# Mamba selective scan and top-2 expert layer, each with post layernorm

A Trainium2 kernel in Tile, and a series of changes to it. Each change is traced through the code, then its result is given.

The kernel splits four sequences of 1024 rows into eight units of 512 rows; each unit runs a projection, convolution and softplus, 16 scan steps, an output projection with layernorm, then eight experts and a second layernorm. Every piece of work after the constant set-up is first added to a `Plan` as an op with its engine, modelled cost, reads, writes and a `place`. `Plan.order()` simulates the engines and returns one list, in which an op appears only after its dependencies and only when each tag it needs has a free slot and, `mm` aside, the right turn. The list is then issued under `tc.manual_schedule`; each `Buf` makes its tile at the first call, and Tile adds the semaphores and slot waits. Scan sums for one unit gather in the single PSUM tile `y`, while `mm` gives four rotating banks for all other matmuls.

## The reference

~~~python
import numpy as np
import jax
import jax.numpy as jnp
def _softmax(x, axis=-1):
    return jax.nn.softmax(x, axis=axis)
def _gelu(x):
    return jax.nn.gelu(x, approximate=True)
def _silu(x):
    return jax.nn.silu(x)
def _sigmoid(x):
    return jax.nn.sigmoid(x)
def _layernorm(x, axis=-1, eps=1e-05):
    m = jnp.mean(x, axis=axis, keepdims=True)
    v = jnp.var(x, axis=axis, keepdims=True)
    return (x - m) / jnp.sqrt(v + eps)
def _scatter_add(tgt, idx, src, axis=0):
    return tgt.at[idx].add(src)
def _segment_sum(src, seg, n):
    return jax.ops.segment_sum(src, seg, n)
kernel_name = 'mk_seq_postln_d1_jaxref_r8_698a29'
def setup_inputs(seed: int=0):
    np.random.seed(seed)
    _w = jnp.asarray
    def _L0_attn_setup():
        import jax, jax.numpy as jnp
        import numpy as np
        B, L = (4, 256)
        D_MODEL, D_INNER, D_STATE, DT_RANK, D_CONV = (128, 256, 16, 64, 4)
        key = jax.random.key(seed)
        ks = jax.random.split(key, 10)
        s = lambda k, shape, sc: jax.random.normal(k, shape, dtype=jnp.float32) * sc
        return {'x': s(ks[0], (B, L, D_MODEL), 1.0), 'W_in': s(ks[1], (2 * D_INNER, D_MODEL), D_MODEL ** (-0.5)), 'conv_w': s(ks[2], (D_INNER, D_CONV), D_CONV ** (-0.5)), 'conv_b': s(ks[3], (D_INNER,), 0.02), 'A_log': jnp.log(jnp.arange(1, D_STATE + 1, dtype=jnp.float32)), 'D': jnp.ones((D_INNER,), dtype=jnp.float32), 'W_x': s(ks[4], (DT_RANK + 2 * D_STATE, D_INNER), D_INNER ** (-0.5)), 'W_dt': s(ks[5], (D_INNER, DT_RANK), DT_RANK ** (-0.5)), 'b_dt': s(ks[6], (D_INNER,), 0.02) - 4.0, 'W_out': s(ks[7], (D_MODEL, D_INNER), D_INNER ** (-0.5))}
    _L0_attn_in = _L0_attn_setup()
    def _L0_ffn_setup():
        import jax, jax.numpy as jnp
        import numpy as np
        E = 8
        K = 2
        D = 128
        P = 512
        key = jax.random.key(seed)
        ks = jax.random.split(key, 8)
        s = lambda fan_in: 1.0 / np.sqrt(fan_in)
        x = jax.random.normal(ks[0], (2, 256, D), dtype=jnp.float32)
        W1 = jax.random.normal(ks[1], (E, D, P), dtype=jnp.float32) * s(D)
        b1 = jax.random.normal(ks[2], (E, P), dtype=jnp.float32) * 0.01
        W2 = jax.random.normal(ks[3], (E, P, D), dtype=jnp.float32) * s(P)
        b2 = jax.random.normal(ks[4], (E, D), dtype=jnp.float32) * 0.01
        Wr = jax.random.normal(ks[5], (D, E), dtype=jnp.float32) * s(D)
        br = jax.random.normal(ks[6], (E,), dtype=jnp.float32) * 0.01
        return {'x': x, 'W1': W1, 'b1': b1, 'W2': W2, 'b2': b2, 'Wr': Wr, 'br': br}
    _L0_ffn_in = _L0_ffn_setup()
    _d = {'L0_attn_x': _L0_attn_in['x'], 'L0_attn_W_in': _L0_attn_in['W_in'], 'L0_attn_conv_w': _L0_attn_in['conv_w'], 'L0_attn_conv_b': _L0_attn_in['conv_b'], 'L0_attn_A_log': _L0_attn_in['A_log'], 'L0_attn_D': _L0_attn_in['D'], 'L0_attn_W_x': _L0_attn_in['W_x'], 'L0_attn_W_dt': _L0_attn_in['W_dt'], 'L0_attn_b_dt': _L0_attn_in['b_dt'], 'L0_attn_W_out': _L0_attn_in['W_out'], 'L0_ffn_W1': _L0_ffn_in['W1'], 'L0_ffn_b1': _L0_ffn_in['b1'], 'L0_ffn_W2': _L0_ffn_in['W2'], 'L0_ffn_b2': _L0_ffn_in['b2'], 'L0_ffn_Wr': _L0_ffn_in['Wr'], 'L0_ffn_br': _L0_ffn_in['br']}
    _x0 = _d['L0_attn_x']
    _d['L0_attn_x'] = jax.random.normal(jax.random.fold_in(jax.random.key(seed), 1), (4, 1024, 128), dtype=_x0.dtype)
    del _x0
    return _d
def reference(L0_attn_x, L0_attn_W_in, L0_attn_conv_w, L0_attn_conv_b, L0_attn_A_log, L0_attn_D, L0_attn_W_x, L0_attn_W_dt, L0_attn_b_dt, L0_attn_W_out, L0_ffn_W1, L0_ffn_b1, L0_ffn_W2, L0_ffn_b2, L0_ffn_Wr, L0_ffn_br):
    def _L0_attn_ref(x, W_in, conv_w, conv_b, A_log, D, W_x, W_dt, b_dt, W_out):
        import jax, jax.numpy as jnp
        import numpy as np
        B, L = (4, 256)
        D_MODEL, D_INNER, D_STATE, DT_RANK, D_CONV = (128, 256, 16, 64, 4)
        Bb, Ll, _ = x.shape
        xz = x @ W_in.T
        xr, z = jnp.split(xz, 2, axis=-1)
        xc = jax.lax.conv_general_dilated(xr.transpose(0, 2, 1), conv_w[:, None, :], window_strides=(1,), padding=[(D_CONV - 1, 0)], dimension_numbers=('NCH', 'OIH', 'NCH'), feature_group_count=D_INNER) + conv_b[None, :, None]
        xs = jax.nn.silu(xc.transpose(0, 2, 1))
        x_dbl = xs @ W_x.T
        dt_r, b_sel, c_sel = jnp.split(x_dbl, [DT_RANK, DT_RANK + D_STATE], axis=-1)
        dt = jax.nn.softplus(dt_r @ W_dt.T + b_dt)
        a_diag = -jnp.exp(A_log)
        def step(h, inp):
            dt_t, b_t, c_t, x_t = inp
            a_bar = jnp.exp(dt_t[:, :, None] * a_diag)
            h = a_bar * h + (dt_t * x_t)[:, :, None] * b_t[:, None, :]
            y = jnp.einsum('bds,bs->bd', h, c_t) + D * x_t
            return (h, y)
        h0 = jnp.zeros((Bb, D_INNER, D_STATE), dtype=x.dtype)
        _, ys = jax.lax.scan(step, h0, (dt.transpose(1, 0, 2), b_sel.transpose(1, 0, 2), c_sel.transpose(1, 0, 2), xs.transpose(1, 0, 2)))
        y = ys.transpose(1, 0, 2)
        return y * jax.nn.silu(z) @ W_out.T
    def _L0_ffn_ref(x, W1, b1, W2, b2, Wr, br):
        import jax, jax.numpy as jnp
        import numpy as np
        E = 8
        K = 2
        D = 128
        P = 512
        B, S, _ = x.shape
        xf = x.reshape(B * S, D)
        scores = xf @ Wr + br
        _, top_idx = jax.lax.top_k(scores, K)
        mask = jax.nn.one_hot(top_idx, E, dtype=scores.dtype).sum(-2) > 0
        router_weights = jax.nn.softmax(jnp.where(mask, scores, -jnp.inf), axis=-1)
        h = jax.nn.gelu(jnp.einsum('td,edp->etp', xf, W1) + b1[:, None, :])
        y = jnp.einsum('etp,epd->etd', h, W2) + b2[:, None, :]
        out = jnp.einsum('te,etd->td', router_weights, y)
        return out.reshape(B, S, D)
    x = L0_attn_x
    x = _layernorm(x + _L0_attn_ref(x, L0_attn_W_in, L0_attn_conv_w, L0_attn_conv_b, L0_attn_A_log, L0_attn_D, L0_attn_W_x, L0_attn_W_dt, L0_attn_b_dt, L0_attn_W_out), axis=-1)
    x = _layernorm(x + _L0_ffn_ref(x, L0_ffn_W1, L0_ffn_b1, L0_ffn_W2, L0_ffn_b2, L0_ffn_Wr, L0_ffn_br), axis=-1)
    return x
_drawn_inputs = setup_inputs
def setup_inputs(seed=0):
    import zlib
    import numpy as np
    out = dict(_drawn_inputs(seed))
    spreads = {'L0_attn_D': (1.0, 0.2)}
    factors = {'L0_attn_b_dt': 64.0,
     'L0_ffn_b1': 8.0,
     'L0_ffn_b2': 8.0,
     'L0_attn_W_x': 8.0,
     'L0_attn_W_dt': 8.0,
     'L0_attn_A_log': 8.0}
    for name, (base, spread) in spreads.items():
        noise = np.random.default_rng([zlib.crc32(name.encode()), seed]).standard_normal(out[name].shape)
        drawn = base * np.exp(spread * noise) if base else spread * noise
        out[name] = jnp.asarray(drawn.astype(out[name].dtype))
    for name, factor in factors.items():
        out[name] = (out[name] * factor).astype(out[name].dtype)
    return out
~~~

## The kernel

This version passes the check below.

~~~python
from contextlib import ExitStack
import concourse.bass as bass
import concourse.tile as tile
from concourse import mybir
from concourse._compat import with_exitstack
from concourse.masks import make_identity
F32 = mybir.dt.float32
AF = mybir.ActivationFunctionType
ALU = mybir.AluOpType
AX = mybir.AxisListType
P = 128
T = 512
NTC = T // P
EPS = 1e-5
TOPK = 2
LOG1P_K = 0.00523269410982686
LOG1P = [
    (1.0093576908111572, 1.1060622930526733),
    (-0.08225175738334656, 3.2574684619903564),
    (-1.42473566532135, 2.70210337638855),
    (-2.3216865062713623, 0.43240681290626526),
]
class Buf:
    def __init__(self, plan, tag, make):
        self.plan, self.tag, self.make = plan, tag, make
        self.tile, self.left, self.writers, self.readers = None, 0, {}, {}
        self.turn, self.taken = None, False
    def __call__(self):
        if self.tile is None:
            self.tile = self.make()
        return self.tile
class Plan:
    HOP = {"PE": 0.3, "DVE": 0.12, "ACT": 0.15, "POOL": 0.15}
    def __init__(self):
        self.ops, self.room, self.place = [], {}, 0.0
        self.turn = {}
    def buf(self, tag, count, make):
        if tag is not None:
            self.room[tag] = count
        return Buf(self, tag, make)
    @staticmethod
    def _clash(table, key):
        for k, ops in table.items():
            if key is None or k is None or k == key:
                yield from ops
    def add(self, engine, cost, run, reads=(), writes=(), table=None, lag=0.0, place=None):
        op = {
            "n": len(self.ops), "engine": engine, "cost": cost, "run": run, "table": table,
            "lag": lag, "place": self.place if place is None else place, "deps": {}, "takes": [],
            "uses": [],
        }
        norm = lambda xs: [x if isinstance(x, tuple) else (x, None) for x in xs]
        reads, writes = norm(reads), norm(writes)
        for b, k in reads:
            for d in self._clash(b.writers, k):
                op["deps"][d["n"]] = True
        for b, k in writes:
            if b.tag is not None and b not in op["takes"]:
                op["takes"].append(b)
                if b.turn is None:
                    b.turn = self.turn[b.tag] = self.turn.get(b.tag, -1) + 1
            for d in self._clash(b.writers, k):
                op["deps"].setdefault(d["n"], d["engine"] != engine)
            for d in self._clash(b.readers, k):
                op["deps"].setdefault(d["n"], d["engine"] != engine)
        for b, k in writes:
            if k is None:
                b.writers, b.readers = {None: [op]}, {}
            else:
                b.writers[k] = [op]
                b.readers[k] = []
        for b, k in reads:
            b.readers.setdefault(k, []).append(op)
        for b in {id(b): b for b, _ in reads + writes}.values():
            if b.tag is not None:
                b.left += 1
                op["uses"].append(b)
        self.ops.append(op)
    def order(self, near=0.3, switch=1.28, loth=0.5, ahead=24.0, free_tags=("mm",)):
        free, now_table, slots = {}, {}, {}
        for tag, count in self.room.items():
            slots[tag] = [0.0] * count
        end, last_use = {}, {}
        waits = [len(op["deps"]) for op in self.ops]
        after = [[] for _ in self.ops]
        for op in self.ops:
            for d in op["deps"]:
                after[d].append(op)
        ready = [op for op in self.ops if not op["deps"]]
        done, turns = [], dict.fromkeys(self.room, 0)
        left = sorted(self.ops, key=lambda op: -op["place"])
        while ready:
            best = None
            while "start" in left[-1]:
                left.pop()
            limit = left[-1]["place"] + ahead
            by_engine = {}
            for op in ready:
                t = 0.0 if op["place"] <= limit else float("inf")
                for d in op["deps"]:
                    p = self.ops[d]
                    hop = 0.0 if p["engine"] == op["engine"] else self.HOP.get(p["engine"], 0.1)
                    t = max(t, end[d] + hop)
                for b in op["takes"]:
                    if b.taken:
                        continue
                    t = max(t, min(slots[b.tag], default=float("inf")))
                    if b.tag not in free_tags and b.turn != turns[b.tag]:
                        t = float("inf")
                if t == float("inf"):
                    continue
                e = op["engine"]
                t = max(t, free.get(e, 0.0))
                s = t
                if op["table"] is not None and now_table.get(e) not in op["table"]:
                    s = t + loth
                by_engine.setdefault(e, []).append((s, t, op))
            for e, c in by_engine.items():
                first = min(s for s, _, _ in c)
                s, t, op = min(
                    (x for x in c if x[0] <= first + near), key=lambda x: (x[2]["place"], x[2]["n"])
                )
                if best is None or (t, op["n"]) < best[:2]:
                    best = (t, op["n"], op)
            assert best is not None, "the plan is stuck"
            t, n, op = best
            e = op["engine"]
            if op["table"] is not None and now_table.get(e) not in op["table"]:
                now_table[e] = op["table"][0]
                t += switch
            op["start"] = t
            free[e] = t + op["cost"]
            end[n] = t + op["cost"] + op["lag"]
            for b in op["takes"]:
                if not b.taken:
                    b.taken = True
                    slots[b.tag].remove(min(slots[b.tag]))
                    turns[b.tag] += 1
            for b in op["uses"]:
                b.left -= 1
                last_use[id(b)] = max(last_use.get(id(b), 0.0), end[n])
                if b.left == 0:
                    slots[b.tag].append(last_use[id(b)] + 0.1)
            ready.remove(op)
            done.append(op)
            for q in after[n]:
                waits[q["n"]] -= 1
                if waits[q["n"]] == 0:
                    ready.append(q)
        assert len(done) == len(self.ops)
        self.span = max(end.values())
        return done
    def issue(self, order):
        for op in order:
            for b in op["uses"]:
                b.left += 1
        for op in order:
            op["run"]()
            for b in op["uses"]:
                b.left -= 1
                if b.left == 0:
                    b.tile = None
@with_exitstack
def tile_mamba_moe_postln(
    ctx: ExitStack,
    tc: tile.TileContext,
    x: bass.AP,
    w_in_t: bass.AP,
    conv_w: bass.AP,
    conv_b: bass.AP,
    a_log: bass.AP,
    d_skip: bass.AP,
    w_x_t: bass.AP,
    w_dt_t: bass.AP,
    b_dt: bass.AP,
    w_out_t: bass.AP,
    w1: bass.AP,
    b1: bass.AP,
    w2: bass.AP,
    b2: bass.AP,
    wr: bass.AP,
    br: bass.AP,
    out: bass.AP,
):
    nc = tc.nc
    B, L, DM = x.shape
    DI = conv_w.shape[0]
    KC = conv_w.shape[1]
    NS = a_log.shape[0]
    RK = w_dt_t.shape[0]
    NX = RK + 2 * NS
    E, _, PF = w1.shape
    NDC = DI // P
    NPC = PF // P
    NH = L // T
    NU = B * NH
    TP = T + KC - 1
    const = ctx.enter_context(tc.tile_pool(name="const", bufs=1))
    io = ctx.enter_context(tc.tile_pool(name="io", bufs=2))
    seq = ctx.enter_context(tc.tile_pool(name="seq", bufs=2))
    tmp = ctx.enter_context(tc.tile_pool(name="tmp", bufs=1))
    small = ctx.enter_context(tc.tile_pool(name="small", bufs=2))
    scan = ctx.enter_context(tc.tile_pool(name="scan", bufs=2))
    dram = ctx.enter_context(tc.tile_pool(name="dram", bufs=2, space=bass.MemoryType.DRAM))
    ps_y = ctx.enter_context(tc.tile_pool(name="ps_y", bufs=1, space=bass.MemoryType.PSUM))
    ps_u = ctx.enter_context(tc.tile_pool(name="ps_u", bufs=1, space=bass.MemoryType.PSUM))
    ps_m = ctx.enter_context(tc.tile_pool(name="ps_m", bufs=4, space=bass.MemoryType.PSUM))
    ident = const.tile([P, P], F32, name="ident")
    make_identity(nc, ident)
    w_in_sb = const.tile([P, 2 * DI], F32, name="w_in_sb")
    nc.sync.dma_start(out=w_in_sb, in_=w_in_t)
    conv_w_sb = const.tile([P, NDC, KC], F32, name="conv_w_sb")
    nc.sync.dma_start(out=conv_w_sb, in_=conv_w.rearrange("(c p) k -> p c k", p=P))
    vecs = const.tile([P, 3, NDC], F32, name="vecs")
    for j, v in enumerate((conv_b, d_skip, b_dt)):
        nc.sync.dma_start(out=vecs[:, j, :], in_=v.rearrange("(c p) -> p c", p=P))
    w_x_sb = const.tile([P, NDC, NX], F32, name="w_x_sb")
    nc.sync.dma_start(out=w_x_sb, in_=w_x_t.rearrange("(c p) n -> p c n", p=P))
    w_dt_sb = const.tile([RK, DI], F32, name="w_dt_sb")
    nc.sync.dma_start(out=w_dt_sb, in_=w_dt_t)
    nega = const.tile([P, NS], F32, name="nega")
    nc.sync.dma_start(out=nega, in_=a_log.partition_broadcast(P))
    nc.scalar.activation(nega, nega, AF.Exp)
    nc.vector.tensor_scalar_mul(nega, nega, -1.0)
    w_out_sb = const.tile([P, NDC, DM], F32, name="w_out_sb")
    nc.gpsimd.dma_start(out=w_out_sb, in_=w_out_t.rearrange("(c p) m -> p c m", p=P))
    wr_sb = const.tile([P, E], F32, name="wr_sb")
    nc.gpsimd.dma_start(out=wr_sb, in_=wr)
    br_sb = const.tile([P, E], F32, name="br_sb")
    nc.gpsimd.dma_start(out=br_sb, in_=br.partition_broadcast(P))
    b1_sb = const.tile([P, E, NPC], F32, name="b1_sb")
    nc.gpsimd.dma_start(out=b1_sb, in_=b1)
    w1_sb = const.tile([P, E, PF], F32, name="w1_sb")
    nc.gpsimd.dma_start(out=w1_sb, in_=w1.rearrange("e d f -> d e f"))
    w2_sb = const.tile([P, E, NPC, DM], F32, name="w2_sb")
    nc.gpsimd.dma_start(out=w2_sb, in_=w2.rearrange("e (c p) d -> p e c d", p=P))
    b2_sb = const.tile([NTC * E, NTC, DM], F32, name="b2_sb")
    nc.gpsimd.memset(b2_sb, 0.0)
    for c in range(NTC):
        nc.gpsimd.dma_start(out=b2_sb[c * E : (c + 1) * E, c, :], in_=b2)
    eps = const.tile([P, 1], F32, name="eps")
    nc.gpsimd.memset(eps, EPS)
    shift = const.tile([P, len(LOG1P)], F32, name="shift")
    for j, (b, _) in enumerate(LOG1P):
        nc.gpsimd.memset(shift[:, j : j + 1], b)
    skip_sb = const.tile([P, NDC, P], F32, name="skip_sb")
    for c in range(NDC):
        nc.vector.tensor_scalar_mul(skip_sb[:, c, :], ident, vecs[:, 1, c : c + 1])
    before = const.tile([P, E, E], F32, name="before")
    nc.gpsimd.memset(before, 1.0)
    nc.gpsimd.affine_select(
        out=before,
        in_=before,
        pattern=[[1, E], [-1, E]],
        compare_op=ALU.is_gt,
        fill=0.0,
        base=0,
        channel_multiplier=0,
    )
    plan = Plan()
    def sb(pool, shape, tag, bufs, name):
        return plan.buf(tag, bufs, lambda: pool.tile(shape, F32, tag=tag, name=name, bufs=bufs))
    def psum(name):
        return plan.buf("mm", 4, lambda: ps_m.tile([P, T], F32, tag="mm", name=name))
    def dve(cols, run, reads, writes, psum=False):
        plan.add("DVE", 0.2 + cols * 1.0e-3, run, reads, writes)
    def act(cols, run, reads, writes, table=None, place=None):
        plan.add("ACT", 0.22 + cols * 0.92e-3, run, reads, writes, table=table, place=place)
    def pe(cost, run, reads, writes, place=None):
        plan.add("PE", cost, run, reads, writes, place=place)
    def rows(i):
        b, half = divmod(i, NH)
        return b, slice(half * T, (half + 1) * T)
    EXP, GELU, SILU, SQRT = ("exp",), ("gelu",), ("silu",), ("sqrt",)
    def load_x(i, st):
        b, r = rows(i)
        st["x"] = t = sb(io, [P, NTC, DM], "x", 3, f"x_{i}")
        plan.add(
            "SP",
            1.0,
            lambda: nc.sync.dma_start(
                out=t(), in_=x[b, r, :].rearrange("(c p) d -> p c d", p=P)
            ),
            (),
            [t],
            lag=2.5,
        )
    def transposed(src, name):
        pt = psum(f"pt_{name}")
        def run():
            for c in range(NTC):
                nc.tensor.transpose(pt()[:, c * P : (c + 1) * P], src()[:, c, :], ident)
        pe(0.5, run, [src], [pt])
        t = sb(io, [P, T], "tr", 2, f"tr_{name}")
        act(T, lambda: nc.scalar.copy(t(), pt()), [pt], [t])
        return t
    def layernorm(dst, src, name):
        stats = sb(small, [P, NTC, 6], "stats", 2, f"stats_{name}")
        mv = sb(small, [P, NTC, 2], "mv", 2, f"mv_{name}")
        rstd = sb(small, [P, 2, NTC], "rstd", 2, f"rstd_{name}")
        def moments():
            for c in range(NTC):
                nc.vector.bn_stats(stats()[:, c, :], src()[:, c, :])
            for c in range(NTC):
                nc.vector.bn_aggr(mv()[:, c, :], stats()[:, c, :])
        plan.add("DVE", 1.7, moments, [src], [stats, mv])
        act(
            0,
            lambda: nc.scalar.activation(rstd()[:, 0, :], mv()[:, :, 1], AF.Sqrt, bias=eps),
            [mv],
            [rstd],
            SQRT,
        )
        def invert():
            nc.vector.reciprocal(rstd()[:, 0, :], rstd()[:, 0, :])
            nc.vector.scalar_tensor_tensor(
                rstd()[:, 1, :], mv()[:, :, 0], -1.0, rstd()[:, 0, :], op0=ALU.mult, op1=ALU.mult
            )
        plan.add("DVE", 0.35, invert, [mv, rstd], [rstd])
        def normalize():
            for c in range(NTC):
                nc.scalar.activation(
                    dst()[:, c, :],
                    src()[:, c, :],
                    AF.Identity,
                    bias=rstd()[:, 1, c : c + 1],
                    scale=rstd()[:, 0, c : c + 1],
                )
        plan.add("ACT", 1.36, normalize, [src, rstd], [dst])
    last_xr = {}
    def project(i, st):
        half = i % NH
        xt = transposed(st["x"], f"x{i}")
        xr = sb(seq, [P, NDC, TP], "xr", 2, f"xr_{i}")
        if half == 0:
            plan.add(
                "POOL", 0.15, lambda: nc.gpsimd.memset(xr()[:, :, : KC - 1], 0.0), (), [(xr, "pad")]
            )
        else:
            prev = last_xr[i - 1]
            act(
                0,
                lambda: nc.scalar.copy(xr()[:, :, : KC - 1], prev()[:, :, T:]),
                [prev],
                [(xr, "pad")],
            )
        last_xr[i] = xr
        pps = [psum(f"pxr_{i}_{c}") for c in range(NDC)]
        for c in range(NDC):
            pp = pps[c]
            def mm(c=c, pp=pp):
                nc.tensor.matmul(
                    pp(), w_in_sb[:, c * P : (c + 1) * P], xt(), start=True, stop=True
                )
            pe(0.86, mm, [xt], [pp])
            def cp(c=c, pp=pp):
                nc.scalar.copy(xr()[:, c, KC - 1 :], pp())
            act(T, cp, [pp], [(xr, c)])
        cv = sb(tmp, [P, NDC, T], "cv", 1, f"cv_{i}")
        for c in range(NDC):
            for k in range(KC):
                def tap(c=c, k=k):
                    if k == 0:
                        nc.vector.tensor_scalar_mul(
                            cv()[:, c, :], xr()[:, c, 0:T], conv_w_sb[:, c, 0:1]
                        )
                    else:
                        nc.vector.scalar_tensor_tensor(
                            cv()[:, c, :],
                            xr()[:, c, k : k + T],
                            conv_w_sb[:, c, k : k + 1],
                            cv()[:, c, :],
                            op0=ALU.mult,
                            op1=ALU.add,
                        )
                dve(T, tap, [(xr, c), (xr, "pad")] + [(cv, c)] * (k > 0), [(cv, c)])
        zs = sb(seq, [P, NTC, DI], "zs", 2, f"zs_{i}")
        xs = sb(seq, [P, NDC, T], "xs", 2, f"xs_{i}")
        for c in range(NDC):
            def fxs(c=c):
                nc.scalar.activation(
                    xs()[:, c, :], cv()[:, c, :], AF.Silu, bias=vecs[:, 0, c : c + 1]
                )
            act(T, fxs, [(cv, c)], [(xs, c)], SILU)
        for h in range(NTC // 2):
            pp = psum(f"pz_{i}_{h}")
            def mm(h=h, pp=pp):
                for k in range(2):
                    c = 2 * h + k
                    nc.tensor.matmul(
                        pp()[:, k * DI : (k + 1) * DI],
                        xt()[:, c * P : (c + 1) * P],
                        w_in_sb[:, DI:],
                        start=True,
                        stop=True,
                    )
            pe(0.88, mm, [xt], [pp])
            def fzs(h=h, pp=pp):
                nc.scalar.activation(
                    zs()[:, 2 * h : 2 * h + 2, :].rearrange("p c d -> p (c d)"), pp(), AF.Silu
                )
            act(T, fzs, [pp], [(zs, h)], SILU)
        st["zs"], st["xs"] = zs, xs
    def select(i, st):
        xs = st["xs"]
        px = psum(f"px_{i}")
        def mm():
            for c in range(NDC):
                nc.tensor.matmul(
                    px()[:NX, :], w_x_sb[:, c, :], xs()[:, c, :], start=(c == 0), stop=(c == NDC - 1)
                )
        pe(1.75, mm, [xs], [px])
        xd = sb(io, [NX, T], "xd", 2, f"xd_{i}")
        act(T, lambda: nc.scalar.copy(xd(), px()[:NX, :]), [px], [xd])
        bcd = plan.buf(
            "bcd", 2, lambda: dram.tile([2, NS, T], F32, tag="bcd", name=f"bcd_{i}")
        )
        plan.add(
            "SP",
            0.3,
            lambda: nc.sync.dma_start(
                out=bcd().rearrange("k s t -> (k s) t"), in_=xd()[RK:NX, :]
            ),
            [xd],
            [bcd],
            lag=2.2,
        )
        dt = sb(seq, [P, NDC, T], "dt", 2, f"dt_{i}")
        ex = sb(tmp, [P, NDC, T], "ex", 1, f"ex_{i}")
        for c in range(NDC):
            pd = psum(f"pd_{i}_{c}")
            def mm(c=c, pd=pd):
                nc.tensor.matmul(
                    pd(), w_dt_sb[:, c * P : (c + 1) * P], xd()[:RK, :], start=True, stop=True
                )
            pe(0.88, mm, [xd], [pd])
            def parts(c=c, pd=pd):
                nc.scalar.activation(ex()[:, c, :], pd(), AF.Abs, bias=vecs[:, 2, c : c + 1])
                nc.scalar.activation(dt()[:, c, :], pd(), AF.Relu, bias=vecs[:, 2, c : c + 1])
            plan.add("ACT", 1.4, parts, [pd], [(ex, c), (dt, c)])
        act(
            2 * T,
            lambda: nc.scalar.activation(ex(), ex(), AF.Exp, scale=-1.0),
            [ex],
            [ex],
            EXP,
        )
        st["bcd"], st["dt"], st["ex"] = bcd, dt, ex
    def softplus(i, st, at):
        dt, ex, xs = st["dt"], st["ex"], st["xs"]
        q = sb(tmp, [P, NDC, T], "cv", 1, f"q_{i}")
        for j, (_, g) in enumerate(LOG1P):
            plan.place = at + j * 0.5
            sq = sb(tmp, [P, NDC, T], "sq", 2, f"sq_{i}_{j}")
            act(
                2 * T,
                lambda j=j, sq=sq: nc.scalar.activation(
                    sq(), ex(), AF.Square, bias=shift[:, j : j + 1]
                ),
                [ex],
                [sq],
            )
            dve(
                2 * T,
                lambda j=j, g=g, sq=sq: nc.vector.scalar_tensor_tensor(
                    q(), sq(), g, q() if j else ex(), op0=ALU.add, op1=ALU.mult
                ),
                [sq, q if j else ex],
                [q],
            )
        dve(
            2 * T,
            lambda: nc.vector.scalar_tensor_tensor(
                dt(), q(), LOG1P_K, dt(), op0=ALU.mult, op1=ALU.add
            ),
            [q, dt],
            [dt],
        )
        dtx = sb(seq, [P, NDC, T], "dtx", 2, f"dtx_{i}")
        dve(
            2 * T,
            lambda: nc.vector.tensor_tensor(dtx(), dt(), xs(), ALU.mult),
            [dt, xs],
            [dtx],
        )
        st["dtx"] = dtx
    state = {}
    def step(i, st, s):
        b, half = divmod(i, NH)
        if s == 0 and half == 0:
            state[b] = sb(small, [P, NS, NDC], "state", 2, f"state_{b}")
        carry = state[b]
        place = plan.place
        bc = sb(scan, [P, 2, T], "bc", 4, f"bc_{i}_{s}")
        bcd, dt, dtx = st["bcd"], st["dt"], st["dtx"]
        plan.add(
            "SP",
            1.9,
            lambda: nc.sync.dma_start(out=bc(), in_=bcd()[:, s, :].partition_broadcast(P)),
            [bcd],
            [bc],
            lag=2.5,
            place=place - 6,
        )
        a = sb(scan, [P, NDC, T], "a", 6, f"a_{i}_{s}")
        act(
            2 * T,
            lambda: nc.scalar.activation(a(), dt(), AF.Exp, scale=nega[:, s : s + 1]),
            [dt],
            [a],
            EXP,
            place=place - 6,
        )
        u = plan.buf("u", 1, lambda: ps_u.tile([P, NDC, T], F32, tag="u", name=f"u_{i}_{s}"))
        h = sb(scan, [P, NDC, T], "h", 2, f"h_{i}_{s}")
        def run():
            nc.vector.tensor_tensor(
                u(), dtx(), bc()[:, 0:1, :].to_broadcast([P, NDC, T]), ALU.mult
            )
            for c in range(NDC):
                nc.vector.tensor_tensor_scan(
                    h()[:, c, :],
                    a()[:, c, :],
                    u()[:, c, :],
                    0.0 if half == 0 else carry()[:, s, c : c + 1],
                    op0=ALU.mult,
                    op1=ALU.add,
                )
        plan.add(
            "DVE", 3.75, run, [dtx, bc, a] + [(carry, s)] * (half > 0), [u, h]
        )
        if half + 1 < NH:
            act(
                0,
                lambda: nc.scalar.copy(carry()[:, s, :], h()[:, :, T - 1]),
                [h],
                [(carry, s)],
                place=place,
            )
        hc = sb(scan, [P, NDC, T], "hc", 3, f"hc_{i}_{s}")
        plan.add(
            "POOL",
            2.9,
            lambda: nc.gpsimd.tensor_tensor(
                hc(), h(), bc()[:, 1:2, :].to_broadcast([P, NDC, T]), ALU.mult
            ),
            [h, bc],
            [hc],
        )
        if s == 0:
            add_skip(i, st)
        y = st["y"]
        def add():
            for k in range(NTC):
                for c in range(NDC):
                    nc.tensor.matmul(
                        y()[:, k, c * P : (c + 1) * P],
                        hc()[:, c, k * P : (k + 1) * P],
                        ident,
                        is_transpose=True,
                        start=False,
                        stop=(s == NS - 1),
                        skip_group_check=True,
                    )
        pe(0.95, add, [hc, y], [y], place=place - 10)
    def add_skip(i, st):
        st["y"] = y = plan.buf(
            "y", 1, lambda: ps_y.tile([P, NTC, DI], F32, tag="y", name=f"y_{i}")
        )
        xs = st["xs"]
        def run():
            for k in range(NTC):
                for c in range(NDC):
                    nc.tensor.matmul(
                        y()[:, k, c * P : (c + 1) * P],
                        xs()[:, c, k * P : (k + 1) * P],
                        skip_sb[:, c, :],
                        start=(k % 2 == 0 and c == 0),
                        stop=False,
                        skip_group_check=True,
                    )
        pe(1.9, run, [xs], [y], place=plan.place - 10)
    def finish_mixer(i, st, at):
        plan.place = at
        yg = sb(tmp, [P, NTC, DI], "sq", 2, f"yg_{i}")
        y, zs = st["y"], st["zs"]
        for h in range(NTC // 2):
            dve(
                T,
                lambda h=h: nc.vector.tensor_tensor(
                    yg()[:, 2 * h : 2 * h + 2, :],
                    y()[:, 2 * h : 2 * h + 2, :],
                    zs()[:, 2 * h : 2 * h + 2, :],
                    ALU.mult,
                ),
                [y, (zs, h)],
                [(yg, h)],
            )
        plan.place = at + 0.5
        yt = sb(tmp, [P, NDC, T], "sq", 2, f"yt_{i}")
        for c in range(NDC):
            pt = psum(f"py_{i}_{c}")
            def tr(c=c, pt=pt):
                for k in range(NTC):
                    nc.tensor.transpose(
                        pt()[:, k * P : (k + 1) * P], yg()[:, k, c * P : (c + 1) * P], ident
                    )
            pe(0.5, tr, [yg], [pt])
            act(T, lambda c=c, pt=pt: nc.scalar.copy(yt()[:, c, :], pt()), [pt], [(yt, c)])
        po = psum(f"po_{i}")
        def proj():
            for k in range(NTC):
                for c in range(NDC):
                    nc.tensor.matmul(
                        po()[:, k * P : (k + 1) * P],
                        yt()[:, c, k * P : (k + 1) * P],
                        w_out_sb[:, c, :],
                        start=(c == 0),
                        stop=(c == NDC - 1),
                    )
        pe(1.9, proj, [yt], [po])
        acc = sb(io, [P, NTC, DM], "acc", 3, f"acc_{i}")
        xin = st["x"]
        dve(
            T,
            lambda: nc.vector.tensor_tensor(
                acc(), po().rearrange("p (c d) -> p c d", d=DM), xin(), ALU.add
            ),
            [po, xin],
            [acc],
        )
        layernorm(acc, acc, f"m{i}")
        plan.place = at + 1.0
        xt = transposed(acc, f"f{i}")
        pr = psum(f"pr_{i}")
        def route():
            for k in range(NTC):
                nc.tensor.matmul(
                    pr()[:, k * E : (k + 1) * E],
                    xt()[:, k * P : (k + 1) * P],
                    wr_sb,
                    start=True,
                    stop=True,
                )
        pe(0.6, route, [xt], [pr])
        full = [P, NTC, E, E]
        sc = sb(small, [P, NTC, E], "sc", 2, f"sc_{i}")
        gt = sb(small, full, "gt", 2, f"gt_{i}")
        eq = sb(small, full, "eq", 2, f"eq_{i}")
        rw = sb(small, [P, NTC, E], "rw", 3, f"rw_{i}")
        top = sb(small, [P, NTC], "top", 2, f"top_{i}")
        tot = sb(small, [P, NTC], "tot", 2, f"tot_{i}")
        def score():
            nc.vector.tensor_tensor(
                sc(),
                pr()[:, : NTC * E].rearrange("p (c e) -> p c e", e=E),
                br_sb.unsqueeze(1).to_broadcast([P, NTC, E]),
                ALU.add,
            )
            nc.vector.tensor_reduce(top(), sc(), AX.X, ALU.max)
        plan.add("DVE", 0.37, score, [pr], [sc, top])
        def rank():
            each = sc().unsqueeze(3).to_broadcast(full)
            other = sc().unsqueeze(2).to_broadcast(full)
            nc.vector.tensor_tensor(gt(), other, each, ALU.is_gt)
            nc.vector.tensor_tensor(eq(), other, each, ALU.is_equal)
            nc.vector.tensor_tensor(eq(), eq(), before.unsqueeze(1).to_broadcast(full), ALU.mult)
            nc.vector.tensor_tensor(gt(), gt(), eq(), ALU.add)
            nc.vector.tensor_reduce(rw(), gt(), AX.X, ALU.add)
            nc.vector.tensor_tensor(
                sc(), sc(), top().unsqueeze(2).to_broadcast([P, NTC, E]), ALU.subtract
            )
        plan.add("DVE", 2.25, rank, [sc, top], [gt, eq, rw, sc])
        act(0, lambda: nc.scalar.activation(sc(), sc(), AF.Exp), [sc], [sc], EXP)
        def weigh():
            nc.vector.scalar_tensor_tensor(
                rw(), rw(), float(TOPK), sc(), op0=ALU.is_lt, op1=ALU.mult
            )
            nc.vector.tensor_reduce(tot(), rw(), AX.X, ALU.add)
            nc.vector.reciprocal(tot(), tot())
            nc.vector.tensor_tensor(
                rw(), rw(), tot().unsqueeze(2).to_broadcast([P, NTC, E]), ALU.mult
            )
        plan.add("DVE", 0.8, weigh, [rw, sc], [rw, tot])
        plan.place = at + 1.5
        pw = psum(f"pw_{i}")
        pe(
            0.3,
            lambda: nc.tensor.transpose(
                pw()[: NTC * E, :P], rw().rearrange("p c e -> p (c e)"), ident
            ),
            [rw],
            [pw],
        )
        rwt = sb(small, [NTC * E, P], "rwt", 2, f"rwt_{i}")
        act(P, lambda: nc.scalar.copy(rwt(), pw()[: NTC * E, :P]), [pw], [rwt])
        pb = psum(f"pb_{i}")
        pe(
            0.88,
            lambda: nc.tensor.matmul(
                pb(), rwt(), b2_sb.rearrange("r c d -> r (c d)"), start=True, stop=True
            ),
            [rwt],
            [pb],
        )
        dve(
            T,
            lambda: nc.vector.tensor_tensor(
                acc(), pb().rearrange("p (c d) -> p c d", d=DM), acc(), ALU.add
            ),
            [pb, acc],
            [acc],
        )
        st["acc"], st["xt"], st["rw"] = acc, xt, rw
    def expert(i, st, e, at):
        plan.place = at
        xt, rw, acc = st["xt"], st["rw"], st["acc"]
        ht = sb(io, [P, NPC, T], "ht", 2, f"ht_{i}_{e}")
        for k in range(NPC):
            ph = psum(f"ph_{i}_{e}_{k}")
            def up(k=k, ph=ph):
                nc.tensor.matmul(
                    ph(), w1_sb[:, e, k * P : (k + 1) * P], xt(), start=True, stop=True
                )
            pe(0.87, up, [xt], [ph])
            def gelu(k=k, ph=ph):
                nc.scalar.activation(
                    ht()[:, k, :], ph(), AF.Gelu_apprx_tanh, bias=b1_sb[:, e, k : k + 1]
                )
            act(T, gelu, [ph], [(ht, k)], GELU)
        plan.place = at + 0.7
        py = psum(f"py_{i}_{e}")
        for c in range(NTC):
            def down(c=c):
                for k in range(NPC):
                    nc.tensor.matmul(
                        py()[:, c * DM : (c + 1) * DM],
                        ht()[:, k, c * P : (c + 1) * P],
                        w2_sb[:, e, k, :],
                        start=(k == 0),
                        stop=(k == NPC - 1),
                    )
            pe(0.9, down, [ht], [(py, c)])
        def gather():
            for c in range(NTC):
                nc.vector.scalar_tensor_tensor(
                    acc()[:, c, :],
                    py()[:, c * DM : (c + 1) * DM],
                    rw()[:, c, e : e + 1],
                    acc()[:, c, :],
                    op0=ALU.mult,
                    op1=ALU.add,
                )
        plan.add("DVE", 1.37, gather, [py, rw, acc], [acc])
    def store(i, st):
        b, r = rows(i)
        o = sb(io, [P, NTC, DM], "o", 2, f"o_{i}")
        layernorm(o, st["acc"], f"o{i}")
        plan.add(
            "SP",
            1.0,
            lambda: nc.sync.dma_start(
                out=out[b, r, :].rearrange("(c p) d -> p c d", p=P), in_=o()
            ),
            [o],
            (),
            lag=2.0,
        )
    units = [{} for _ in range(NU)]
    def prepare(i, at):
        st = units[i]
        plan.place = at - 1
        load_x(i, st)
        plan.place = at
        project(i, st)
        plan.place = at + 3
        select(i, st)
        softplus(i, st, at + 5)
    prepare(0, -12.0)
    for i in range(NU):
        st = units[i]
        for s in range(NS):
            plan.place = float(NS * i + s)
            step(i, st, s)
            if s == 1 and i + 1 < NU:
                prepare(i + 1, NS * i + 3.0)
        at = float(NS * (i + 1))
        finish_mixer(i, st, at - 10.0)
        for e in range(E):
            expert(i, st, e, at + 3.0 + 1.6 * e)
        plan.place = at + 3.0 + 1.6 * E
        store(i, st)
    order = plan.order()
    E_ = mybir.EngineType
    with tc.manual_schedule(engines={E_.PE, E_.DVE, E_.Activation, E_.Pool, E_.SP}):
        plan.issue(order)
_OUTS = [((4, 1024, 128), "float32")]
def kernel(**inputs):
    import numpy as np
    import concourse.bacc as bacc
    from concourse.bass_utils import run_bass_kernel_spmd
    def get(name):
        return np.asarray(inputs[name])
    arrays = {
        "x": get("L0_attn_x"),
        "w_in_t": get("L0_attn_W_in").T,
        "conv_w": get("L0_attn_conv_w"),
        "conv_b": get("L0_attn_conv_b"),
        "a_log": get("L0_attn_A_log"),
        "d_skip": get("L0_attn_D"),
        "w_x_t": get("L0_attn_W_x").T,
        "w_dt_t": get("L0_attn_W_dt").T,
        "b_dt": get("L0_attn_b_dt"),
        "w_out_t": get("L0_attn_W_out").T,
        "w1": get("L0_ffn_W1"),
        "b1": get("L0_ffn_b1").reshape(8, 4, 128).transpose(2, 0, 1),
        "w2": get("L0_ffn_W2"),
        "b2": get("L0_ffn_b2"),
        "wr": get("L0_ffn_Wr"),
        "br": get("L0_ffn_br"),
    }
    arrays = {f"in_{k}_dram": np.ascontiguousarray(v) for k, v in arrays.items()}
    nc = bacc.Bacc("TRN2", target_bir_lowering=False, num_devices=1)
    args = [
        nc.dram_tensor(k, v.shape, mybir.dt.from_np(v.dtype), kind="ExternalInput").ap()
        for k, v in arrays.items()
    ]
    for i, (shape, dtype) in enumerate(_OUTS):
        dt = mybir.dt.from_np(np.dtype(dtype))
        args.append(nc.dram_tensor(f"out_{i}_dram", shape, dt, kind="ExternalOutput").ap())
    with tile.TileContext(nc) as tc:
        tile_mamba_moe_postln(tc, *args)
    r = run_bass_kernel_spmd(nc, [arrays], core_ids=[0])
    return r.results[0]["out_0_dram"]
~~~

## The check

Each version is built for the chip and then run in the instruction-level simulator with its race detector on. The run must end, and the outputs must be finite and agree with the reference within bounds. A version can fail by a data race (a PSUM bank conflict among them), a semaphore race, a deadlock, NaN or inf, wrong values, a read of memory that it has not written, or a refusal by the build. The simulator fills memory that was never written with NaN and refuses most reads of bytes that still belong to an earlier tile. Tile gives a tile its slot at its first write; tiles of one tag take their slots in the order in which the code first writes them, while other ready work may be reordered; a deadlock over slots is found when the kernel is built.

## Change 1, to the kernel above

~~~diff
--- before.py
+++ after.py
@@ -55,10 +55,9 @@
             for d in self._clash(b.writers, k):
                 op["deps"][d["n"]] = True
         for b, k in writes:
-            if b.tag is not None and b not in op["takes"]:
+            if not b.writers and b.tag is not None and b not in op["takes"]:
                 op["takes"].append(b)
-                if b.turn is None:
-                    b.turn = self.turn[b.tag] = self.turn.get(b.tag, -1) + 1
+                b.turn = self.turn[b.tag] = self.turn.get(b.tag, -1) + 1
             for d in self._clash(b.writers, k):
                 op["deps"].setdefault(d["n"], d["engine"] != engine)
             for d in self._clash(b.readers, k):
@@ -76,7 +75,7 @@
                 b.left += 1
                 op["uses"].append(b)
         self.ops.append(op)
-    def order(self, near=0.3, switch=1.28, loth=0.5, ahead=24.0, free_tags=("mm",)):
+    def order(self, near=0.3, switch=1.28, loth=2.0, ahead=14.0, free_tags=("mm",)):
         free, now_table, slots = {}, {}, {}
         for tag, count in self.room.items():
             slots[tag] = [0.0] * count
@@ -122,7 +121,7 @@
                 )
                 if best is None or (t, op["n"]) < best[:2]:
                     best = (t, op["n"], op)
-            assert best is not None, "the plan is stuck"
+            assert best is not None, ("the plan is stuck", len(done), {t: [len(v)] for t, v in slots.items()}, [(o["n"], o["engine"], o["place"], [b.tag for b in o["takes"]]) for o in ready][:30])
             t, n, op = best
             e = op["engine"]
             if op["table"] is not None and now_table.get(e) not in op["table"]:
@@ -500,7 +499,7 @@
             [bcd],
             [bc],
             lag=2.5,
-            place=place - 6,
+            place=place - 2,
         )
         a = sb(scan, [P, NDC, T], "a", 6, f"a_{i}_{s}")
         act(
@@ -509,7 +508,7 @@
             [dt],
             [a],
             EXP,
-            place=place - 6,
+            place=place - 2,
         )
         u = plan.buf("u", 1, lambda: ps_u.tile([P, NDC, T], F32, tag="u", name=f"u_{i}_{s}"))
         h = sb(scan, [P, NDC, T], "h", 2, f"h_{i}_{s}")
@@ -562,7 +561,7 @@
                         stop=(s == NS - 1),
                         skip_group_check=True,
                     )
-        pe(0.95, add, [hc, y], [y], place=place - 10)
+        pe(0.95, add, [hc, y], [y], place=place + 1)
     def add_skip(i, st):
         st["y"] = y = plan.buf(
             "y", 1, lambda: ps_y.tile([P, NTC, DI], F32, tag="y", name=f"y_{i}")
@@ -579,7 +578,7 @@
                         stop=False,
                         skip_group_check=True,
                     )
-        pe(1.9, run, [xs], [y], place=plan.place - 10)
+        pe(1.9, run, [xs], [y], place=plan.place + 0.9)
     def finish_mixer(i, st, at):
         plan.place = at
         yg = sb(tmp, [P, NTC, DI], "sq", 2, f"yg_{i}")
@@ -785,12 +784,13 @@
             if s == 1 and i + 1 < NU:
                 prepare(i + 1, NS * i + 3.0)
         at = float(NS * (i + 1))
-        finish_mixer(i, st, at - 10.0)
+        finish_mixer(i, st, at)
         for e in range(E):
             expert(i, st, e, at + 3.0 + 1.6 * e)
         plan.place = at + 3.0 + 1.6 * E
         store(i, st)
     order = plan.order()
+    print("PLAN", plan.span)
     E_ = mybir.EngineType
     with tc.manual_schedule(engines={E_.PE, E_.DVE, E_.Activation, E_.Pool, E_.SP}):
         plan.issue(order)
~~~

The change lets only the first-added writer of a `Buf` take its slot and turn, moves the `bc`, `a`, `add`, `add_skip` and `finish_mixer` places, and sets `loth=2.0, ahead=14.0`. Two things are to be checked: whether `order()` places no keyed writer of a buffer such as `ht`, `cv` or `xr` before its taking op, and whether `order()` completes with these places and window.

In `project` the taps write `(cv, 0)` and `(cv, 1)`, and neither key depends on the other. Under `if not b.writers and b.tag is not None`, only tap `c=0, k=0` carries `cv` in `takes`. Tag `cv` has one slot, with turns `cv_0`, `q_0`, `cv_1`. Once all ops at place -12 have started, the lowest is -9 and the limit 5, so `project(1)` at 3 is admitted. The first `q_0` op stands behind `px`, `xd`, two `parts`, the `Exp` with its switch and a `Square`. The DVE is idle meanwhile, so unit 1's `(cv, 1)` taps go first; its `c=0` taps wait for turn 2.

So `cv_1` is written before `q_0` and holds the slot. It is released after `fxs` for `c=0`, whose taps stand behind `q_0` on the DVE, which `manual_schedule` keeps in list order. `q_0` waits for `cv_1`, and `cv_1` waits for `q_0`. Two `sq` tiles then wait for `q_0`, and four `bc` tiles for `dtx_0`.

`order()` itself completes, since its own count still shows the `cv` slot free for `q_0`.

Verdict: it deadlocks.

Result: the version deadlocked.

~~~text
DeadlockException: Deadlock detected!
Tile bc_0_4_290 (needed by I-291, InstDMACopy from kernel.py::498) is waiting for a slot of tag 'bc' of pool 'scan' (bufs=4); all of that tag's slots are held by bc_0_0_211, bc_0_1_222, bc_0_2_233, bc_0_3_239.
Tile q_0_246 (needed by I-247, InstTensorScalarPtr from kernel.py::464) is waiting for a slot of tag 'cv' of pool 'tmp' (bufs=1); all of that tag's slots are held by cv_1_231.
Tile sq_0_2_249 (needed by I-250, InstActivation from kernel.py::456) is waiting for a slot of tag 'sq' of pool 'tmp' (bufs=2); all of that tag's slots are held by sq_0_0_242, sq_0_1_244.
If the tiles on a line above must be live at the same time, raise bufs= for their tag or give some of them another tag.
  line 831, in kernel: with tile.TileContext(nc) as tc:
~~~

## Change 2, to the kernel above

~~~diff
--- before.py
+++ after.py
@@ -76,7 +76,7 @@
                 b.left += 1
                 op["uses"].append(b)
         self.ops.append(op)
-    def order(self, near=0.3, switch=1.28, loth=0.5, ahead=24.0, free_tags=("mm",)):
+    def order(self, near=0.3, switch=1.28, loth=2.0, ahead=14.0, free_tags=("mm",)):
         free, now_table, slots = {}, {}, {}
         for tag, count in self.room.items():
             slots[tag] = [0.0] * count
@@ -122,7 +122,7 @@
                 )
                 if best is None or (t, op["n"]) < best[:2]:
                     best = (t, op["n"], op)
-            assert best is not None, "the plan is stuck"
+            assert best is not None, ("the plan is stuck", len(done), {t: [len(v)] for t, v in slots.items()}, [(o["n"], o["engine"], o["place"], [b.tag for b in o["takes"]]) for o in ready][:30])
             t, n, op = best
             e = op["engine"]
             if op["table"] is not None and now_table.get(e) not in op["table"]:
@@ -500,7 +500,7 @@
             [bcd],
             [bc],
             lag=2.5,
-            place=place - 6,
+            place=place - 2,
         )
         a = sb(scan, [P, NDC, T], "a", 6, f"a_{i}_{s}")
         act(
@@ -509,7 +509,7 @@
             [dt],
             [a],
             EXP,
-            place=place - 6,
+            place=place - 2,
         )
         u = plan.buf("u", 1, lambda: ps_u.tile([P, NDC, T], F32, tag="u", name=f"u_{i}_{s}"))
         h = sb(scan, [P, NDC, T], "h", 2, f"h_{i}_{s}")
@@ -562,7 +562,7 @@
                         stop=(s == NS - 1),
                         skip_group_check=True,
                     )
-        pe(0.95, add, [hc, y], [y], place=place - 10)
+        pe(0.95, add, [hc, y], [y], place=place + 1)
     def add_skip(i, st):
         st["y"] = y = plan.buf(
             "y", 1, lambda: ps_y.tile([P, NTC, DI], F32, tag="y", name=f"y_{i}")
@@ -579,7 +579,7 @@
                         stop=False,
                         skip_group_check=True,
                     )
-        pe(1.9, run, [xs], [y], place=plan.place - 10)
+        pe(1.9, run, [xs], [y], place=plan.place + 0.9)
     def finish_mixer(i, st, at):
         plan.place = at
         yg = sb(tmp, [P, NTC, DI], "sq", 2, f"yg_{i}")
@@ -785,15 +785,17 @@
             if s == 1 and i + 1 < NU:
                 prepare(i + 1, NS * i + 3.0)
         at = float(NS * (i + 1))
-        finish_mixer(i, st, at - 10.0)
+        finish_mixer(i, st, at)
         for e in range(E):
             expert(i, st, e, at + 3.0 + 1.6 * e)
         plan.place = at + 3.0 + 1.6 * E
         store(i, st)
     order = plan.order()
+    print("PLAN", plan.span)
     E_ = mybir.EngineType
     with tc.manual_schedule(engines={E_.PE, E_.DVE, E_.Activation, E_.Pool, E_.SP}):
-        plan.issue(order)
+        for op in order:
+            op["run"]()
 _OUTS = [((4, 1024, 128), "float32")]
 def kernel(**inputs):
     import numpy as np
~~~

The change moves the places of `bc`, `a`, `add`, `add_skip` and `finish_mixer`, sets `loth=2.0, ahead=14.0`, and runs each `op["run"]()` directly in place of `plan.issue(order)`. Two things are to be checked: whether `order()` reaches every op within the `ahead` window and the turns, and whether each tile's slot is released without `b.tile = None` after its last use.

Every writer of a tagged `Buf` carries it in `takes`, and the one placed first sets `b.taken`, so a slot is counted out at the real first write. `cv_0`, `q_0` and `cv_1` take turns at places -12, -7 and 3. `bc` of step `s`, at `s - 2`, waits for the POOL product of `s - 4`; `hc` at `s` waits for `add` of `s - 3`, at `s - 2`; `add_skip` at `16i + 0.9` waits for the `yg` reads of `y` at `16i`. Outside `mm`, no blocker has a higher place than its waiter, so a limit of the lowest unstarted place plus 14 always contains it. The readers of an `mm` tile share its writer's place, so they are inside the limit too; the `mm` slots have no turn, and among starts within `near` the lowest place wins, which puts a ready `down` ahead of the next expert's `up` matmuls. Every op is reached.

`b.tile = None` only drops a Python reference; a tile's release depends on its recorded accessors. `order()` passes a slot on when `b.left == 0`, so all accesses of the old tile stand earlier in the list than the new tile's first write. Each slot wait points backward and is met.

Verdict: it passes the check.

Result: the version passed the check.

## Change 3, to the kernel above

~~~diff
--- before.py
+++ after.py
@@ -785,15 +785,16 @@
             if s == 1 and i + 1 < NU:
                 prepare(i + 1, NS * i + 3.0)
         at = float(NS * (i + 1))
-        finish_mixer(i, st, at - 10.0)
+        finish_mixer(i, st, at)
         for e in range(E):
             expert(i, st, e, at + 3.0 + 1.6 * e)
         plan.place = at + 3.0 + 1.6 * E
         store(i, st)
     order = plan.order()
-    E_ = mybir.EngineType
-    with tc.manual_schedule(engines={E_.PE, E_.DVE, E_.Activation, E_.Pool, E_.SP}):
-        plan.issue(order)
+    print("PLAN", plan.span)
+    with tc.manual_schedule():
+        for op in order:
+            op["run"]()
 _OUTS = [((4, 1024, 128), "float32")]
 def kernel(**inputs):
     import numpy as np
~~~

The change places `finish_mixer` at `at`, calls `tc.manual_schedule()` without an `engines` set, and runs the ops directly in place of `plan.issue(order)`. Two things are to be checked: whether `tc.manual_schedule()` without `engines` yields a schedule in which every slot wait can be met, and whether `order()` keeps the `y` and `sq` turns free of a cycle with `finish_mixer` later.

`order()` appends an op only when its `deps` are done and `slots` holds an entry for each untaken `Buf` it takes; an entry returns when `b.left == 0`. So every read and release that a write needs stands earlier in the list. Take the first op not yet run: all earlier ones have run, tiles of its tag are first written in code order, and the count leaves it a slot. It can run whether the schedule keeps the list or moves ready work, so no waits close into a circle. Direct `op["run"]()` calls reuse the one tile of each `Buf`.

`add_skip` of unit `i` has place `16i - 10` and needs the single `y` slot, last read by the `yg` products of unit `i - 1`, now at `16i`. That is 10 higher, inside `ahead=24.0`. Those products need `hc` of step 15, at `16i - 1`, and follow the `sq` turns of unit `i`, at `16i - 8` to `16i - 6.5`. Neither needs the new `y`, so no cycle forms.

Verdict: it passes the check.

Result: the version passed the check.

## Change 4, on top of change 2

~~~diff
--- before.py
+++ after.py
@@ -24,7 +24,6 @@
     def __init__(self, plan, tag, make):
         self.plan, self.tag, self.make = plan, tag, make
         self.tile, self.left, self.writers, self.readers = None, 0, {}, {}
-        self.turn, self.taken = None, False
     def __call__(self):
         if self.tile is None:
             self.tile = self.make()
@@ -55,10 +54,9 @@
             for d in self._clash(b.writers, k):
                 op["deps"][d["n"]] = True
         for b, k in writes:
-            if b.tag is not None and b not in op["takes"]:
+            if not b.writers and b.tag is not None and b not in op["takes"]:
                 op["takes"].append(b)
-                if b.turn is None:
-                    b.turn = self.turn[b.tag] = self.turn.get(b.tag, -1) + 1
+                b.turn = self.turn[b.tag] = self.turn.get(b.tag, -1) + 1
             for d in self._clash(b.writers, k):
                 op["deps"].setdefault(d["n"], d["engine"] != engine)
             for d in self._clash(b.readers, k):
@@ -102,8 +100,6 @@
                     hop = 0.0 if p["engine"] == op["engine"] else self.HOP.get(p["engine"], 0.1)
                     t = max(t, end[d] + hop)
                 for b in op["takes"]:
-                    if b.taken:
-                        continue
                     t = max(t, min(slots[b.tag], default=float("inf")))
                     if b.tag not in free_tags and b.turn != turns[b.tag]:
                         t = float("inf")
@@ -132,10 +128,8 @@
             free[e] = t + op["cost"]
             end[n] = t + op["cost"] + op["lag"]
             for b in op["takes"]:
-                if not b.taken:
-                    b.taken = True
-                    slots[b.tag].remove(min(slots[b.tag]))
-                    turns[b.tag] += 1
+                slots[b.tag].remove(min(slots[b.tag]))
+                turns[b.tag] += 1
             for b in op["uses"]:
                 b.left -= 1
                 last_use[id(b)] = max(last_use.get(id(b), 0.0), end[n])
@@ -150,16 +144,6 @@
         assert len(done) == len(self.ops)
         self.span = max(end.values())
         return done
-    def issue(self, order):
-        for op in order:
-            for b in op["uses"]:
-                b.left += 1
-        for op in order:
-            op["run"]()
-            for b in op["uses"]:
-                b.left -= 1
-                if b.left == 0:
-                    b.tile = None
 @with_exitstack
 def tile_mamba_moe_postln(
     ctx: ExitStack,
~~~

The change removes the default of `turn`, all of `taken` and the unused `issue`, and gives the slot and turn of each `Buf` to its first-added writer alone. Two things are to be checked: whether every `Buf` read by `order()` through `takes` has its `turn` set, and whether no later-added keyed writer of `ht`, `cv`, `yg` or `xr` is ordered before the op that takes the slot.

`op["takes"].append(b)` and the assignment of `b.turn` stand in the same branch, so every `Buf` that `order()` meets through `takes` has a turn. The deleted `issue` had no caller.

The taps of `project` write `(cv, 0)` and `(cv, 1)` independently, and `not b.writers` leaves `cv` in the `takes` of tap `c=0, k=0` only. The tag's one slot has the turns `cv_0`, `q_0`, `cv_1`. When the ops at -12 have started, the limit is -9 + 14 = 5, which admits `project(1)` at 3. `q_0` still needs two `parts`, an `Exp` and a `Square` on ACT, and no other op is ready on the DVE, so the four `(cv, 1)` taps of unit 1 are placed ahead of it. The `c=0` taps wait for turn 2.

`cv_1` thus gets the slot first. `q_0` waits for its release, the release waits for `fxs` of `c=0`, and that waits for taps behind `q_0` on the DVE. Behind this circle, `sq` stays full with two tiles and `bc` with four.

Verdict: it deadlocks.

Result: the version deadlocked.

~~~text
DeadlockException: Deadlock detected!
Tile bc_0_4_290 (needed by I-291, InstDMACopy from kernel.py::483) is waiting for a slot of tag 'bc' of pool 'scan' (bufs=4); all of that tag's slots are held by bc_0_0_211, bc_0_1_222, bc_0_2_233, bc_0_3_239.
Tile q_0_246 (needed by I-247, InstTensorScalarPtr from kernel.py::449) is waiting for a slot of tag 'cv' of pool 'tmp' (bufs=1); all of that tag's slots are held by cv_1_231.
Tile sq_0_2_249 (needed by I-250, InstActivation from kernel.py::441) is waiting for a slot of tag 'sq' of pool 'tmp' (bufs=2); all of that tag's slots are held by sq_0_0_242, sq_0_1_244.
If the tiles on a line above must be live at the same time, raise bufs= for their tag or give some of them another tag.
  line 817, in kernel: with tile.TileContext(nc) as tc:
~~~

## Change 5, on top of change 2

~~~diff
--- before.py
+++ after.py
@@ -24,7 +24,6 @@
     def __init__(self, plan, tag, make):
         self.plan, self.tag, self.make = plan, tag, make
         self.tile, self.left, self.writers, self.readers = None, 0, {}, {}
-        self.turn, self.taken = None, False
     def __call__(self):
         if self.tile is None:
             self.tile = self.make()
@@ -55,10 +54,9 @@
             for d in self._clash(b.writers, k):
                 op["deps"][d["n"]] = True
         for b, k in writes:
-            if b.tag is not None and b not in op["takes"]:
+            if not b.writers and b.tag is not None and b not in op["takes"]:
                 op["takes"].append(b)
-                if b.turn is None:
-                    b.turn = self.turn[b.tag] = self.turn.get(b.tag, -1) + 1
+                b.turn = self.turn[b.tag] = self.turn.get(b.tag, -1) + 1
             for d in self._clash(b.writers, k):
                 op["deps"].setdefault(d["n"], d["engine"] != engine)
             for d in self._clash(b.readers, k):
@@ -102,8 +100,6 @@
                     hop = 0.0 if p["engine"] == op["engine"] else self.HOP.get(p["engine"], 0.1)
                     t = max(t, end[d] + hop)
                 for b in op["takes"]:
-                    if b.taken:
-                        continue
                     t = max(t, min(slots[b.tag], default=float("inf")))
                     if b.tag not in free_tags and b.turn != turns[b.tag]:
                         t = float("inf")
@@ -132,10 +128,8 @@
             free[e] = t + op["cost"]
             end[n] = t + op["cost"] + op["lag"]
             for b in op["takes"]:
-                if not b.taken:
-                    b.taken = True
-                    slots[b.tag].remove(min(slots[b.tag]))
-                    turns[b.tag] += 1
+                slots[b.tag].remove(min(slots[b.tag]))
+                turns[b.tag] += 1
             for b in op["uses"]:
                 b.left -= 1
                 last_use[id(b)] = max(last_use.get(id(b), 0.0), end[n])
@@ -150,16 +144,6 @@
         assert len(done) == len(self.ops)
         self.span = max(end.values())
         return done
-    def issue(self, order):
-        for op in order:
-            for b in op["uses"]:
-                b.left += 1
-        for op in order:
-            op["run"]()
-            for b in op["uses"]:
-                b.left -= 1
-                if b.left == 0:
-                    b.tile = None
 @with_exitstack
 def tile_mamba_moe_postln(
     ctx: ExitStack,
@@ -582,7 +566,7 @@
         pe(1.9, run, [xs], [y], place=plan.place + 0.9)
     def finish_mixer(i, st, at):
         plan.place = at
-        yg = sb(tmp, [P, NTC, DI], "sq", 2, f"yg_{i}")
+        yg = sb(tmp, [P, NTC, DI], "yg", 1, f"yg_{i}")
         y, zs = st["y"], st["zs"]
         for h in range(NTC // 2):
             dve(
@@ -597,7 +581,7 @@
                 [(yg, h)],
             )
         plan.place = at + 0.5
-        yt = sb(tmp, [P, NDC, T], "sq", 2, f"yt_{i}")
+        yt = sb(tmp, [P, NDC, T], "yt", 1, f"yt_{i}")
         for c in range(NDC):
             pt = psum(f"py_{i}_{c}")
             def tr(c=c, pt=pt):
@@ -791,9 +775,7 @@
         plan.place = at + 3.0 + 1.6 * E
         store(i, st)
     order = plan.order()
-    print("PLAN", plan.span)
-    E_ = mybir.EngineType
-    with tc.manual_schedule(engines={E_.PE, E_.DVE, E_.Activation, E_.Pool, E_.SP}):
+    with tc.manual_schedule():
         for op in order:
             op["run"]()
 _OUTS = [((4, 1024, 128), "float32")]
~~~

The change lets only the first-added writer take a slot, gives `yg` and `yt` tags of their own with one buffer each, removes `issue`, and calls `tc.manual_schedule()` without `engines`. Two things are to be checked: whether all SBUF pools still fit a partition with the `yg` and `yt` slots added, and whether no keyed writer of `ht` or `yg` is ordered before its taking op.

`tmp` now holds `cv` and `ex` at 4 KiB each, `sq` at 2 x 4, `yg` at 4 and `yt` at 4: 24 KiB per partition. `io` holds 16 for `ht`, 12 for `x` and `acc`, and 12 for `tr`, `xd` and `o`: 40. `seq` holds four tags of 2 x 4 plus two `xr` tiles of 4128 bytes: 40.06. `const` is 40.875, with `w1_sb` and `w2_sb` at 16 each, and `small` is 6.31. These five sum to 151.25 KiB. `scan` needs (4 + 6 + 2 + 3) x 4 = 60, so the total is 211.25. The Trainium skill's page "SBUF — State Buffer" gives about 208 usable per partition, which leaves under 57 for `scan`. The pools do not fit.

The ordering place holds a second fault: `(cv, 1)` taps no longer carry `cv` in `takes` and can be listed before the turn of `q_0`. That concerns slot waits, resolved when `TileContext` exits. The pools belong to the exit stack of `tile_mamba_moe_postln`, which closes earlier, so the space fault is met first.

Verdict: the build refuses it.

Result: the version was refused by the build.

~~~text
ValueError: Not enough space for pool "scan" with 60 kb per partition, max_allocated=0 in MemoryType.SB. There was 56.59375 kb per partition left
  Pool allocated at kernel.py:187
  line 816, in kernel: tile_mamba_moe_postln(tc, *args)
~~~

## Change 6, on top of change 2

~~~diff
--- before.py
+++ after.py
@@ -509,7 +509,7 @@
             [dt],
             [a],
             EXP,
-            place=place - 2,
+            place=place - 6,
         )
         u = plan.buf("u", 1, lambda: ps_u.tile([P, NDC, T], F32, tag="u", name=f"u_{i}_{s}"))
         h = sb(scan, [P, NDC, T], "h", 2, f"h_{i}_{s}")
@@ -579,7 +579,7 @@
                         stop=False,
                         skip_group_check=True,
                     )
-        pe(1.9, run, [xs], [y], place=plan.place + 0.9)
+        pe(1.9, run, [xs], [y], place=plan.place - 10)
     def finish_mixer(i, st, at):
         plan.place = at
         yg = sb(tmp, [P, NTC, DI], "sq", 2, f"yg_{i}")
@@ -794,8 +794,7 @@
     print("PLAN", plan.span)
     E_ = mybir.EngineType
     with tc.manual_schedule(engines={E_.PE, E_.DVE, E_.Activation, E_.Pool, E_.SP}):
-        for op in order:
-            op["run"]()
+        plan.issue(order)
 _OUTS = [((4, 1024, 128), "float32")]
 def kernel(**inputs):
     import numpy as np
~~~

The change moves the `a` activation to `place - 6` and the `add_skip` matmuls to `plan.place - 10`, and issues the ops through `plan.issue(order)`. Two things are to be checked: whether `add_skip` takes the single `y` slot only after the previous unit's `finish_mixer` reads are ordered, and whether `issue` sets `b.tile = None` only after the last op that uses each `Buf`.

Tag `y` has one slot. `y` of unit `i - 1` is used by its `add_skip`, 16 `add` ops and two `yg` products, and `slots["y"]` gets its entry back only when `b.left` reaches 0. So `add_skip` of unit `i` cannot be placed before both `yg` reads. Its place is now `16i - 10`; the `yg` products and the last `add` they need sit at `16i`, and the limit from `16i - 10` is `16i + 4`, so the window admits them. Nothing in that chain reads the new `y`. The `a` op at `s - 6` waits, with six slots, for the scan of step `s - 6` at an equal place.

`add` raises `b.left` once per op for each distinct tagged `Buf`, and `order()` lowers it once per op, so `issue` starts from zero. It counts all `uses` first, then lowers after each run, and sets `b.tile = None` at the last one. Every `Buf` called by a `run` stands in that op's reads or writes, so no tile is made twice.

Verdict: it passes the check.

Result: the version passed the check.

## Change 7, on top of change 2

~~~diff
--- before.py
+++ after.py
@@ -597,7 +597,7 @@
                 [(yg, h)],
             )
         plan.place = at + 0.5
-        yt = sb(tmp, [P, NDC, T], "sq", 2, f"yt_{i}")
+        yt = sb(tmp, [P, NDC, T], "yt", 1, f"yt_{i}")
         for c in range(NDC):
             pt = psum(f"py_{i}_{c}")
             def tr(c=c, pt=pt):
@@ -791,9 +791,7 @@
         plan.place = at + 3.0 + 1.6 * E
         store(i, st)
     order = plan.order()
-    print("PLAN", plan.span)
-    E_ = mybir.EngineType
-    with tc.manual_schedule(engines={E_.PE, E_.DVE, E_.Activation, E_.Pool, E_.SP}):
+    with tc.manual_schedule():
         for op in order:
             op["run"]()
 _OUTS = [((4, 1024, 128), "float32")]
~~~

The change gives `yt` a tag of its own with one buffer in place of a share of `sq`, and calls `tc.manual_schedule()` without an `engines` set. Two things are to be checked: whether the SBUF pools still fit a partition with the `yt` slot added, and whether `tc.manual_schedule()` without `engines` yields a schedule in which every slot wait can be met.

Before the diff the pools take `const` 40.875, `io` 40, `seq` 40.06, `tmp` 16, `small` 6.31 and `scan` 60 KiB per partition, 203.25 in all. `yt` is `[P, NDC, T]` in `F32`, 2 x 512 x 4 bytes, so its slot adds 4 KiB to `tmp`. The sum is 207.25, within the 208 that remain of 224 after the 16 KiB of descriptor scratch, as the Trainium skill's page "SBUF — State Buffer" states. The pools fit.

`order()` lists a tile's first write only after enough earlier tiles of its tag have had their last use. For `yt`, the single slot is free again after `proj`, 16 places before the next unit's `yt`; `sq` now serves only the softplus squares and `yg`. Every writer carries its `Buf` in `takes`, so `taken` marks the real first write. The first op of the list not yet run thus has its inputs and a slot, because tiles of a tag are first written in code order. That holds whether the list is kept or ready work moves, so every slot wait is met.

Verdict: it passes the check.

Result: the version passed the check.
